# A change to a kernel

A Trainium2 kernel in raw Bass. Each change is traced through the code before it is run; then its result is given, and at the end why.

## The inputs

From the reference program:

~~~python
kernel_name = 'mk_adaln_ffn_d1_seqx_r2_e0f863'
~~~

The reference program's inputs, by name, type and shape:

~~~text
x: float32 [16, 512, 512]
itok_B_0_2: int32 [16]
L0_cond_W1: float32 [512, 128]
L0_cond_b1: float32 [128]
L0_cond_v: float32 [128]
L0_ffn_ln_gamma: float32 [512]
L0_ffn_ln_beta: float32 [512]
L0_ffn_fc1_q: int32 [512, 2048]
L0_ffn_fc1_scales: float32 [4, 2048]
L0_ffn_fc1_bias: float32 [2048]
L0_ffn_fc2_q: int32 [2048, 512]
L0_ffn_fc2_scales: float32 [16, 512]
L0_ffn_fc2_bias: float32 [512]
~~~

## The kernel

This version passes the check below.

~~~python
from contextlib import ExitStack
import concourse.bass as bass
from concourse import mybir
ALU = mybir.AluOpType
ACT = mybir.ActivationFunctionType
AX_X = mybir.AxisListType.X
F32 = mybir.dt.float32
F32R = mybir.dt.float32r
I32 = mybir.dt.int32
P = 128
Q = 32
NEG = -1e30
EPS = 1e-5
def build(nc, x, itok, cond_w, cond_b, cond_v, gamma, beta, fc1_q, fc1_s, fc1_b, fc2_q, fc2_s, fc2_b, out):
    B, S, D = x.shape
    F = fc1_q.shape[1]
    NJ = S // P
    ND = D // P
    NF = F // P
    NG = NF // ND
    assert tuple(cond_w.shape) == (D, P)
    assert S == 512 and D == 512 and NJ == 4 and ND == 4 and NF == 16 and B % 2 == 0
    SLOT = 544
    POOL_CONSTS = 7
    A_STEPS = 50
    with ExitStack() as ctx:
        def sb(name, shape, dt=F32):
            return ctx.enter_context(nc.sbuf_tensor(name, shape, dt))
        def sem(name):
            return ctx.enter_context(nc.semaphore(name))
        with ExitStack() as raw:
            q1, s1, q2, s2 = (raw.enter_context(nc.sbuf_tensor(name, shape, dt)) for name, shape, dt in (
                ("fc1_codes", [P, ND, F], I32), ("fc1_scaled", [P, ND, F], F32),
                ("fc2_codes", [P, NF, D], I32), ("fc2_scaled", [P, NF, D], F32)))
        w1_hi = sb("w1_hi", [P, ND, F], F32R)
        w1_lo = sb("w1_lo", [P, ND, F], F32R)
        w2_hi = sb("w2_hi", [P, NF, D], F32R)
        w2_lo = sb("w2_lo", [P, NF, D], F32R)
        wc_hi = sb("wc_hi", [P, ND, P], F32R)
        wc_lo = sb("wc_lo", [P, ND, P], F32R)
        hT_hi = sb("hT_hi", [P, ND, S], F32R)
        hT_lo = sb("hT_lo", [P, ND, S], F32R)
        xt = [sb(f"x{p}", [P, NJ, D]) for p in range(2)]
        scratch = sb("scratch", [P, NJ * SLOT])
        xs_hi = [sb(f"xs_hi{i}", [P, D], F32R) for i in range(2)]
        xs_lo = [sb(f"xs_lo{i}", [P, D], F32R) for i in range(2)]
        with ExitStack() as shared:
            h_f = [shared.enter_context(nc.sbuf_tensor(f"h_f{i}", [P, S], F32)) for i in range(2)]
        part_hi = sb("part_hi", [P, S], F32R)
        part_lo = sb("part_lo", [P, S], F32R)
        coef = sb("coef", [P, S], F32R)
        u_rows = sb("u_rows", [P, D], F32R)
        e_all = sb("e_all", [P, NJ, Q])
        y_f = [sb(f"y_f{i}", [P, S]) for i in range(2)]
        y_hi = [sb(f"y_hi{i}", [P, S], F32R) for i in range(2)]
        y_lo = [sb(f"y_lo{i}", [P, S], F32R) for i in range(2)]
        b2h = sb("b2h", [P, D])
        ident = sb("ident", [P, P])
        v_bc = sb("v_bc", [P, P])
        sgn = sb("sgn", [P, P])
        u_sums = sb("u_sums", [P, Q])
        ident_q = sb("ident_q", [P, Q])
        row_kind = sb("row_kind", [P, 4])
        sgn_blk = sb("sgn_blk", [P, NJ])
        pen_sel = sb("pen_sel", [P, NJ])
        pen_own = sb("pen_own", [P, NJ])
        ones = sb("ones", [P, Q])
        b1c = sb("b1c", [P, 1])
        v_col = sb("v_col", [P, 1])
        gam = sb("gam", [P, ND])
        bet = sb("bet", [P, ND])
        b1 = sb("b1", [P, NF])
        tok_i = sb("tok_i", [P, B], I32)
        tok = sb("tok", [P, B])
        is0 = sb("is0", [P, B])
        is1 = sb("is1", [P, B])
        row_i = sb("row_i", [P, NJ], I32)
        blk_i = sb("blk_i", [P, NJ], I32)
        blk_d = sb("blk_d", [P, NJ])
        part_i = sb("part_i", [P, 2], I32)
        part_f = sb("part_f", [P, 2])
        row_f = sb("row_f", [P, NJ])
        row_a = sb("row_a", [P, NJ])
        row_b = sb("row_b", [P, NJ])
        par = sb("par", [P, B, 8])
        cur = sb("cur", [P, 8])
        pen_p = sb("pen_p", [P, P])
        columns4 = sb("columns4", [P, 12 * NJ])
        taken = iter(range(12))
        def small():
            k = next(taken)
            return columns4[:, k * NJ:(k + 1) * NJ]
        pen_c = small()
        blk_max = small()
        s_col = small()
        e_arg = small()
        m_sel = small()
        m_col = sb("m_col", [P, 1])
        dcnt = small()
        c_row = small()
        stats = sb("stats", [P, NJ, 6])
        mv = sb("mv", [P, NJ, 2])
        ve = small()
        nt = small()
        rs_i = small()
        rstd = [small() for _ in range(2)]
        th = scratch[:, 0:S]
        sc_row = scratch[:, SLOT:SLOT + S]
        fwd = scratch[:, 2 * SLOT:2 * SLOT + S + 1]
        bwd = scratch[:, 3 * SLOT:3 * SLOT + S + 1]
        p_f = scratch[:, 2 * SLOT:2 * SLOT + S]
        c_f = scratch[:, 3 * SLOT:3 * SLOT + S]
        pooled = [scratch[:, J * SLOT:J * SLOT + D] for J in range(NJ)]
        wc_f = scratch[:, SLOT:SLOT + ND * P]
        def by_block(ap):
            return ap.rearrange("p (j n) -> p j n", j=NJ)
        def f32(ap):
            return ap.bitcast(F32)
        def bank(name):
            return ctx.enter_context(nc.psum_tensor(name, [P, 512], F32))
        z_ps = [bank(f"z_ps{r}") for r in range(NJ)]
        y_ps = [bank(f"y_ps{i}") for i in range(2)]
        a_ps = [bank(f"a_ps{i}") for i in range(2)]
        wc_in = sem("wc_in")
        cond_in = sem("cond_in")
        v_ready = sem("v_ready")
        const_in = sem("const_in")
        tok_in = sem("tok_in")
        bias_in = sem("bias_in")
        x_in = [[sem(f"x_in{p}_{J}") for J in range(NJ)] for p in range(2)]
        stored = [sem(f"stored{J}") for J in range(NJ)]
        pool_const = sem("pool_const")
        dve_const = sem("dve_const")
        dve_step = sem("dve_step")
        cond_ready = sem("cond_ready")
        w_in = [sem(f"w_in{g}") for g in range(2 * ND)]
        w_unit = [sem(f"w_unit{g}") for g in range(2 * ND)]
        xt_tr = sem("xt_tr")
        xt_hi = sem("xt_hi")
        xt_ready = sem("xt_ready")
        at_done = sem("at_done")
        tanh_done = sem("tanh_done")
        sc_mm = sem("sc_mm")
        sc_ready = sem("sc_ready")
        args_ready = sem("args_ready")
        exp_done = sem("exp_done")
        pc_ready = sem("pc_ready")
        xs_ready = sem("xs_ready")
        xs_used = sem("xs_used")
        usum_done = sem("usum_done")
        usum_ready = sem("usum_ready")
        dsum_done = sem("dsum_done")
        c_ready = sem("c_ready")
        u_done = sem("u_done")
        u_hi = sem("u_hi")
        u_ready = sem("u_ready")
        pz_done = sem("pz_done")
        pooled_done = sem("pooled_done")
        res_added = sem("res_added")
        bias_added = sem("bias_added")
        h_ready = sem("h_ready")
        h_tr = sem("h_tr")
        h_affine = sem("h_affine")
        hT_hi_done = sem("hT_hi_done")
        hT_done = sem("hT_done")
        fc1_done = sem("fc1_done")
        silu_done = sem("silu_done")
        yhi_done = sem("yhi_done")
        split_done = sem("split_done")
        fc2_done = sem("fc2_done")
        final_done = sem("final_done")
        last_rows = sem("last_rows")
        LAST = 2 * NF - 4
        PE_PLAN = {3: [("T", 0)], 4: [("AT", 0), ("T", 1)], 5: [("AT", 1), ("T", 2)], 6: [("AT", 2), ("T", 3)],
                   7: [("AT", 3)], 8: [("SC", 0)], 14: [("USUM", 0), ("U", 0)], 16: [("DSUM", 0)],
                   18: [("PZ", 0)], 19: [("PZ", 1)], 20: [("PZ", 2)], 21: [("PZ", 3)]}
        ACT_PLAN = {3: [("XT", 0)], 4: [("XT", 1)], 5: [("XT", 2)], 6: [("XT", 3)], 7: [("TANH", 0)],
                    8: [("SC", 0)], 12: [("EXP", 0)], 14: [("U", 0)], 18: [("PZ", 0)], 19: [("PZ", 1)],
                    20: [("PZ", 2)], 21: [("PZ", 3)]}
        DVE_PLAN = {3: [("XT", 0)], 4: [("XT", 1)], 5: [("XT", 2)], 6: [("XT", 3)], 7: [("PAR", 0)],
                    8: [("SCAN", 0)], 9: [("COLS", 0)], 10: [("ROWMAX", 0)], 11: [("ARGS", 0)], 12: [("XS", 0)],
                    13: [("PC", 0)], 14: [("USUM", 0)], 15: [("U", 0), ("XS", 1)], 16: [("DSUM", 0)],
                    18: [("LN", 0), ("XS", 2)], 19: [("LN", 1), ("XS", 3)], 20: [("LN", 2)], 21: [("LN", 3)],
                    22: [("RSTD", 0)], 23: [("H", 0)]}
        PE_FIRST = [("AT", 0), ("AT", 1), ("AT", 2), ("AT", 3), ("SC", 0), ("USUM", 0), ("U", 0), ("DSUM", 0),
                    ("PZ", 0), ("PZ", 1), ("PZ", 2), ("PZ", 3)]
        ACT_FIRST = [("XT", 0), ("XT", 1), ("XT", 2), ("XT", 3), ("TANH", 0), ("SC", 0), ("W", 0), ("EXP", 0), ("U", 0),
                     ("PZ", 0), ("PZ", 1), ("PZ", 2), ("W", ND), ("PZ", 3)]
        DVE_FIRST = [("XT", 0), ("XT", 1), ("XT", 2), ("XT", 3), ("PAR", 0), ("D", 0), ("SCAN", 0), ("COLS", 0),
                     ("ROWMAX", 0), ("ARGS", 0), ("XS", 0), ("XS", 1), ("USUM", 0), ("PC", 0), ("U", 0), ("DSUM", 0),
                     ("XS", 2), ("XS", 3), ("L", 0), ("LN", 0), ("D", ND), ("LN", 1), ("LN", 2), ("LN", 3),
                     ("RSTD", 0), ("H", 0), ("L", ND)]
        DVE_LATE = {0: [("D", 1)], 1: [("D", 5)], 2: [("L", 1)], 3: [("D", 2), ("L", 5)], 4: [("D", 6)], 5: [("L", 2)],
                    6: [("L", 6)], 15: [("D", 3)], 16: [("D", 7)], 17: [("L", 3)], 19: [("L", 7)]}
        ACT_LATE = {1: [1], 2: [5], 4: [2], 5: [6], 16: [3], 17: [7]}
        def is_first(a):
            return isinstance(a, int) and a == 0
        def is_last(b):
            return isinstance(b, int) and b == B - 1
        def xs_buffers(a, n):
            return (hT_hi[:, n, :], hT_lo[:, n, :]) if is_first(a) else (xs_hi[n % 2][:], xs_lo[n % 2][:])
        def xt_buffers(a, s):
            if is_first(a):
                return z_ps[s][:], hT_hi[:, s, :], hT_lo[:, s, :]
            return a_ps[0][:], part_hi[:], part_lo[:]
        def w_views(g):
            part = slice((g % ND) * NG, (g % ND + 1) * NG)
            if g < ND:
                cols = slice(part.start * P, part.stop * P)
                return tuple(t[:, :, cols] for t in (q1, s1, w1_hi, w1_lo))
            return tuple(t[:, part, :] for t in (q2, s2, w2_hi, w2_lo))
        block = ctx.enter_context(nc.Block())
        @block.sync
        def _(sp):
            x_dram = x.rearrange("b (j p) d -> (b j) p d", p=P)
            out_dram = out.rearrange("b (j p) d -> (b j) p d", p=P)
            def load_x(a, p):
                for J in range(NJ):
                    sp.dma_start(xt[p][:, J, :], x_dram[bass.ds(a * NJ + J, 1), :, :].rearrange("a p d -> p (a d)")).then_inc(x_in[p][J], 16)
            def store(b, p, J):
                sp.wait_ge(final_done, b * NJ + (J + 1))
                sp.dma_start(out_dram[bass.ds(b * NJ + J, 1), :, :].rearrange("a p d -> p (a d)"), xt[p][:, J, :]).then_inc(stored[J], 16)
            def load_w1(g):
                cols = slice(g * NG * P, (g + 1) * NG * P)
                sp.dma_start(q1[:, :, cols], fc1_q[:, cols].rearrange("(c p) f -> p c f", p=P)).then_inc(w_in[g], 16)
                sp.dma_start(s1[:, :, cols], fc1_s[:, cols].rearrange("(o k) f -> o k f", o=1).to_broadcast([P, ND, NG * P])).then_inc(w_in[g], 16)
            def load_w2(g):
                rows = slice(g * NG, (g + 1) * NG)
                sp.dma_start(q2[:, rows, :], fc2_q[g * NG * P:(g + 1) * NG * P, :].rearrange("(k p) d -> p k d", p=P)).then_inc(w_in[ND + g], 16)
                sp.dma_start(s2[:, rows, :], fc2_s[rows, :].rearrange("(o k) d -> o k d", o=1).to_broadcast([P, NG, D])).then_inc(w_in[ND + g], 16)
            load_x(0, 0)
            load_w1(0)
            load_w2(0)
            sp.dma_start(gam[:], gamma.rearrange("(c p) -> p c", p=P), allow_slow_non_contiguous=True).then_inc(const_in, 16)
            sp.dma_start(bet[:], beta.rearrange("(c p) -> p c", p=P), allow_slow_non_contiguous=True).then_inc(const_in, 16)
            sp.dma_start(b1[:], fc1_b.rearrange("(c p) -> p c", p=P), allow_slow_non_contiguous=True).then_inc(const_in, 16)
            sp.dma_start(b2h[:], fc2_b.rearrange("(o d) -> o d", o=1).to_broadcast([P, D])).then_inc(bias_in, 16)
            load_w1(1)
            load_w2(1)
            load_x(1, 1)
            for g in range(2, ND):
                load_w1(g)
                load_w2(g)
            def turn(b, p):
                for J in range(NJ):
                    store(b - 1, p, J)
                for J in range(NJ):
                    sp.wait_ge(stored[J], b * 16)
                    sp.dma_start(xt[p][:, J, :], x_dram[bass.ds((b + 1) * NJ + J, 1), :, :].rearrange("a p d -> p (a d)")).then_inc(x_in[p][J], 16)
            with sp.Fori(0, B // 2 - 1) as i:
                turn(i * 2 + 1, 0)
                turn(i * 2 + 2, 1)
            for b in (B - 2, B - 1):
                for J in range(NJ):
                    store(b, b % 2, J)
            for J in range(NJ):
                sp.wait_ge(stored[J], 16 * B)
        @block.gpsimd
        def _(pool):
            done = [0]
            def link(ins):
                done[0] += 1
                ins.then_inc(pool_const, 1)
                pool.wait_ge(pool_const, done[0])
            link(nc.gpsimd.iota(row_i[:], pattern=[[P, NJ]], base=0, channel_multiplier=1))
            link(nc.gpsimd.iota(blk_i[:], pattern=[[1, NJ]], base=0, channel_multiplier=0))
            link(nc.gpsimd.memset(ident[:], 0.0))
            link(nc.gpsimd.affine_select(out=ident[:], in_=ident[:], compare_op=ALU.not_equal, fill=1.0, base=0,
                                         pattern=[[-1, P]], channel_multiplier=1))
            link(nc.gpsimd.memset(sgn[:], 0.0))
            link(nc.gpsimd.affine_select(out=sgn[:], in_=sgn[:], compare_op=ALU.is_ge, fill=1.0, base=0,
                                         pattern=[[-1, P]], channel_multiplier=1))
            link(nc.gpsimd.affine_select(out=sgn[:], in_=sgn[:], compare_op=ALU.is_ge, fill=-1.0, base=0,
                                         pattern=[[1, P]], channel_multiplier=-1))
            assert done[0] == POOL_CONSTS
            def residual(a, p, J):
                pool.wait_ge(pooled_done, a * NJ + (J + 1))
                nc.gpsimd.tensor_tensor(xt[p][:, J, :], xt[p][:, J, :], pooled[J], ALU.add).then_inc(res_added, 1)
            def bias(a, p, J):
                pool.wait_ge(res_added, a * NJ + (J + 1))
                if J == 0:
                    pool.wait_ge(h_ready, a * NJ + NJ)
                nc.gpsimd.tensor_tensor(xt[p][:, J, :], xt[p][:, J, :], b2h[:], ALU.add).then_inc(bias_added, 1)
            def stage_a(a, p):
                for J in range(NJ):
                    residual(a, p, J)
                for J in range(NJ):
                    bias(a, p, J)
            pool.wait_ge(bias_in, 16)
            link(nc.gpsimd.tensor_scalar(b2h[:], b2h[:], 0.5, None, ALU.mult))
            stage_a(0, 0)
            with pool.Fori(0, B // 2 - 1) as i:
                stage_a(i * 2 + 1, 1)
                stage_a(i * 2 + 2, 0)
            stage_a(B - 1, 1)
        @block.scalar
        def _(act):
            act.dma_start(wc_f.rearrange("p (c a) -> p c a", c=ND), cond_w.rearrange("(c p) a -> p c a", p=P)).then_inc(wc_in, 16)
            act.dma_start(tok_i[:], itok.rearrange("(o d) -> o d", o=1).to_broadcast([P, B])).then_inc(tok_in, 16)
            act.dma_start(v_col[:], cond_v.rearrange("(p o) -> p o", o=1)).then_inc(cond_in, 16)
            act.dma_start(b1c[:], cond_b.rearrange("(p o) -> p o", o=1)).then_inc(cond_in, 16)
            def copy(o, i):
                return nc.scalar.activation(o, i, ACT.Copy)
            def xt_hi_part(a, s):
                act.wait_ge(xt_tr, a * NJ + (s + 1))
                if s >= 1 and not is_first(a):
                    act.wait_ge(at_done, a * NJ + s)
                bank, hi, _ = xt_buffers(a, s)
                copy(hi, bank).then_inc(xt_hi, 1)
            def tanh(a, _):
                if is_first(a):
                    act.wait_ge(cond_in, 16 * 2)
                act.wait_ge(at_done, a * NJ + NJ)
                nc.scalar.activation(th, a_ps[1][:], ACT.Tanh, bias=b1c[:, 0:1]).then_inc(tanh_done, 1)
            def scores(a, _):
                act.wait_ge(sc_mm, a + 1)
                copy(sc_row, a_ps[0][:]).then_inc(sc_ready, 1)
            def exps(a, _):
                act.wait_ge(args_ready, a + 1)
                nc.scalar.activation(e_all[:, :, 0:3], e_arg[:].rearrange("p (j o) -> p j o", o=1).to_broadcast([P, NJ, 3]),
                                     ACT.Exp).then_inc(exp_done, 1)
                nc.scalar.activation(c_f, c_f, ACT.Exp, bias=m_col[:, 0:1]).then_inc(exp_done, 1)
                for J in range(NJ):
                    blk = p_f[:, J * P:(J + 1) * P]
                    nc.scalar.activation(blk, blk, ACT.Exp, bias=s_col[:, J:J + 1]).then_inc(exp_done, 1)
            def u_hi_part(a, _):
                act.wait_ge(u_done, a + 1)
                copy(u_rows[:], a_ps[0][:]).then_inc(u_hi, 1)
            def pool_rows(a, J):
                if J == 0:
                    act.wait_ge(c_ready, a + 1)
                act.wait_ge(pz_done, a * NJ + (J + 1))
                nc.scalar.activation(pooled[J], a_ps[J % 2][:], ACT.Copy, scale=c_row[:, J:J + 1]).then_inc(pooled_done, 1)
            def h_scaled(a, c):
                act.wait_ge(h_tr, a * ND + (c + 1))
                if c >= 2:
                    act.wait_ge(hT_done, a * ND + (c - 1))
                nc.scalar.activation(h_f[c % 2][:], a_ps[c % 2][:], ACT.Identity, bias=bet[:, c:c + 1],
                                     scale=gam[:, c:c + 1]).then_inc(h_affine, 1)
            steps = {"XT": xt_hi_part, "TANH": tanh, "SC": scores, "EXP": exps, "U": u_hi_part, "PZ": pool_rows}
            def silu(b, k):
                act.wait_ge(fc1_done, b * NF + (k + 1))
                if k >= 2 or not is_first(b):
                    act.wait_ge(split_done, b * NF + (k - 1))
                nc.scalar.activation(y_f[k % 2][:], y_ps[k % 2][:], ACT.Silu, bias=b1[:, k:k + 1]).then_inc(silu_done, 1)
            def w_hi_part(g):
                _, wf, hi, _ = w_views(g)
                act.wait_ge(w_unit[g], 1)
                nc.scalar.activation(hi, wf, ACT.Copy, scale=1.0 if g < ND else 0.5).then_inc(w_unit[g], 1)
            def ffn(b, with_a, first=False):
                for k in range(2):
                    silu(b, k)
                for h in range(LAST):
                    if h % 2 == 0:
                        silu(b, h // 2 + 2)
                    if first:
                        for g in ACT_LATE.get(h, []):
                            w_hi_part(g)
                    if with_a:
                        for name, n in ACT_PLAN.get(h, []):
                            steps[name](b + 1, n)
                if with_a:
                    for c in range(ND):
                        h_scaled(b + 1, c)
            for name, n in ACT_FIRST:
                if name == "W":
                    w_hi_part(n)
                else:
                    steps[name](0, n)
            act.wait_ge(const_in, 16 * 3)
            for c in range(ND):
                h_scaled(0, c)
            ffn(0, True, True)
            ffn(1, True)
            with act.Fori(1, B // 2 - 1) as i:
                ffn(i * 2, True)
                ffn(i * 2 + 1, True)
            ffn(B - 2, True)
            ffn(B - 1, False)
        @block.vector
        def _(dve):
            v = nc.vector
            done = [0]
            def link(ins):
                done[0] += 1
                ins.then_inc(dve_const, 1)
                dve.wait_ge(dve_const, done[0])
            link(v.memset(e_all[:], 0.0))
            link(v.memset(ones[:], 1.0))
            dve.wait_ge(pool_const, 2)
            link(v.tensor_scalar(part_i[:, 0:1], row_i[:, 0:1], 5, None, ALU.logical_shift_right))
            link(v.tensor_scalar(part_i[:, 1:2], row_i[:, 0:1], Q - 1, None, ALU.bitwise_and))
            link(v.tensor_copy(part_f[:], part_i[:]))
            for kind, row, value in ((1, 2, -1.0), (2, 1, -1.0), (3, 0, 1.0)):
                link(v.tensor_scalar(row_kind[:, kind:kind + 1], part_f[:, 1:2], float(row), value, ALU.is_equal, ALU.mult))
            link(v.tensor_copy(blk_d[:], blk_i[:]))
            link(v.tensor_scalar(blk_d[:], blk_d[:], part_f[:, 0:1], None, ALU.subtract))
            link(v.tensor_scalar(sgn_blk[:], blk_d[:], 1.0, -1.0, ALU.min, ALU.max))
            link(v.tensor_scalar(pen_sel[:], blk_d[:], 0.0, NEG, ALU.not_equal, ALU.mult))
            link(v.tensor_scalar(pen_own[:], blk_d[:], 0.0, NEG, ALU.is_equal, ALU.mult))
            link(v.tensor_copy(row_f[:], row_i[:]))
            link(v.tensor_scalar(row_a[:], row_f[:], float(S - 2), None, ALU.subtract))
            link(v.tensor_scalar(row_b[:], row_f[:], -1.0, 1.0, ALU.mult, ALU.add))
            dve.wait_ge(wc_in, 16)
            wc_flat = [t[:].rearrange("p c a -> p (c a)") for t in (wc_hi, wc_lo)]
            link(v.tensor_copy(wc_flat[0], wc_f))
            v.tensor_tensor(wc_flat[1], wc_f, f32(wc_flat[0]), ALU.subtract).then_inc(cond_ready, 1)
            def token_params():
                dve.wait_ge(cond_in, 16 * 2)
                v.tensor_copy(v_bc[:], v_col[:, 0:1].to_broadcast([P, P])).then_inc(v_ready, 1)
                dve.wait_ge(tok_in, 16)
                link(v.tensor_copy(tok[:], tok_i[:]))
                link(v.tensor_scalar(is0[:], tok[:], 0.0, None, ALU.is_equal))
                link(v.tensor_scalar(is1[:], tok[:], 1.0, None, ALU.is_equal))
                link(v.tensor_tensor(par[:, :, 0], is1[:], is0[:], ALU.subtract))
                link(v.tensor_scalar(par[:, :, 1], tok[:], 0.0, NEG, ALU.not_equal, ALU.mult))
                link(v.tensor_scalar(par[:, :, 2], tok[:], 1.0, NEG, ALU.not_equal, ALU.mult))
                link(v.tensor_scalar(par[:, :, 3], par[:, :, 0], 0.0, NEG, ALU.not_equal, ALU.mult))
                for J in range(NJ):
                    cnt = par[:, :, 4 + J]
                    link(v.tensor_scalar(cnt, is0[:], row_a[:, J:J + 1], float(S - 1), ALU.mult, ALU.add))
                    link(v.scalar_tensor_tensor(cnt, is1[:], row_b[:, J:J + 1], cnt, ALU.mult, ALU.add))
                dve.wait_ge(pool_const, POOL_CONSTS)
                link(v.tensor_reduce(ident_q[:], ident[:].rearrange("p (q n) -> p n q", n=Q), AX_X, ALU.add))
            class Chain:
                def __init__(self, a):
                    self.base, self.n = a * A_STEPS, 0
                def count(self, ins):
                    self.n += 1
                    ins.then_inc(dve_step, 1)
                def wait(self):
                    dve.wait_ge(dve_step, self.base + self.n)
                def __call__(self, ins):
                    self.count(ins)
                    self.wait()
            def xt_lo_part(a, s, p, ch):
                dve.wait_ge(xt_hi, a * NJ + (s + 1))
                bank, hi, lo = xt_buffers(a, s)
                v.tensor_tensor(lo, bank, f32(hi), ALU.subtract).then_inc(xt_ready, 1)
            def split_x(a, n, p, ch):
                dve.wait_ge(x_in[p][n], a * 8 + (16 - 8 * p))
                if is_first(a):
                    dve.wait_ge(at_done, NJ)
                else:
                    dve.wait_ge(xs_used, a * NJ + (n - 1))
                hi, lo = xs_buffers(a, n)
                ch(v.tensor_copy(hi, xt[p][:, n, :]))
                v.tensor_tensor(lo, xt[p][:, n, :], f32(hi), ALU.subtract).then_inc(xs_ready, 1)
            def params(a, _, p, ch):
                flat = par[:].rearrange("p b k -> p (b k)")
                ch(v.tensor_copy(cur[:], flat[:, bass.ds(a * 8, 8)]))
                ch(v.tensor_scalar(pen_p[:], sgn[:], cur[:, 0:1], NEG, ALU.is_equal, ALU.mult))
                ch(v.tensor_scalar(pen_c[:], sgn_blk[:], cur[:, 0:1], NEG, ALU.is_equal, ALU.mult))
                ch(v.tensor_tensor(pen_c[:], pen_c[:], pen_own[:], ALU.min))
            def scans(a, _, p, ch):
                dve.wait_ge(sc_ready, a + 1)
                ch(v.memset(fwd[:, 0:1], NEG))
                ch(v.memset(bwd[:, S:S + 1], NEG))
                ch(v.tensor_tensor_scan(fwd[:, 1:S + 1], sc_row, sc_row, NEG, ALU.max, ALU.max))
                ch(v.tensor_tensor_scan(bwd[:, 0:S][:, ::-1], sc_row[:, ::-1], sc_row[:, ::-1], NEG, ALU.max, ALU.max))
            def columns(a, _, p, ch):
                ch(v.tensor_reduce(blk_max[:], by_block(sc_row), AX_X, ALU.max))
                ch(v.tensor_tensor(by_block(th), by_block(sc_row), ident[:].rearrange("p (o n) -> p o n", o=1).to_broadcast([P, NJ, P]), ALU.mult))
                ch(v.tensor_reduce(s_col[:], by_block(th), AX_X, ALU.add))
                ch(v.tensor_tensor(e_arg[:], s_col[:], blk_max[:], ALU.subtract))
                ch(v.tensor_tensor(m_sel[:], blk_max[:], pen_sel[:], ALU.add))
                ch(v.tensor_reduce(m_col[:], m_sel[:], AX_X, ALU.max))
            def row_max(a, _, p, ch):
                ch(v.tensor_tensor(th, fwd[:, 0:S], bwd[:, 1:S + 1], ALU.max))
                ch(v.tensor_scalar(sc_row, fwd[:, 1:S + 1], cur[:, 1:2], None, ALU.add))
                ch(v.scalar_tensor_tensor(sc_row, bwd[:, 0:S], cur[:, 2:3], sc_row, ALU.add, ALU.max))
                ch(v.scalar_tensor_tensor(sc_row, th, cur[:, 3:4], sc_row, ALU.add, ALU.max))
            def exp_args(a, _, p, ch):
                ch(v.tensor_tensor(by_block(p_f), pen_p[:].rearrange("p (o n) -> p o n", o=1).to_broadcast([P, NJ, P]), by_block(sc_row), ALU.subtract))
                v.tensor_tensor(by_block(c_f), pen_c[:].rearrange("p (n o) -> p n o", o=1).to_broadcast([P, NJ, P]), by_block(sc_row),
                                ALU.subtract).then_inc(args_ready, 1)
            def split_pc(a, _, p, ch):
                dve.wait_ge(exp_done, a * 6 + 6)
                ch(v.tensor_copy(part_hi[:], p_f))
                ch(v.tensor_tensor(part_lo[:], p_f, f32(part_hi[:]), ALU.subtract))
                ch(v.tensor_copy(coef[:], c_f))
                v.scalar_tensor_tensor(coef[:], f32(coef[:]), row_kind[:, 1:2], c_f, ALU.mult, ALU.add).then_inc(pc_ready, 1)
            def move_usum(a, _, p, ch):
                dve.wait_ge(usum_done, a + 1)
                v.tensor_scalar(u_sums[:], a_ps[1][:, 0:1].to_broadcast([P, Q]), row_kind[:, 3:4], None, ALU.mult).then_inc(usum_ready, 1)
            def row_scale(a, _, p, ch):
                dve.wait_ge(dsum_done, a + 1)
                ch(v.tensor_tensor(by_block(th[:, 0:P]), by_block(a_ps[1][:, 0:P]),
                                   ident_q[:].rearrange("p (o n) -> p o n", o=1).to_broadcast([P, NJ, Q]), ALU.mult))
                ch(v.tensor_reduce(dcnt[:], by_block(th[:, 0:P]), AX_X, ALU.add))
                ch(v.tensor_tensor(dcnt[:], dcnt[:], cur[:, 4:4 + NJ], ALU.mult))
                v.reciprocal(c_row[:], dcnt[:]).then_inc(c_ready, 1)
            def split_u(a, _, p, ch):
                dve.wait_ge(u_hi, a + 1)
                v.scalar_tensor_tensor(u_rows[:], f32(u_rows[:]), row_kind[:, 2:3], a_ps[0][:], ALU.mult, ALU.add).then_inc(u_ready, 1)
            def row_stats(a, J, p, ch):
                dve.wait_ge(pooled_done, a * NJ + (J + 1))
                ch(v.bn_stats(stats[:, J, :], pooled[J]))
            def row_rstd(a, _, p, ch):
                ch.count(v.memset(ve[:], EPS))
                for J in range(NJ):
                    ch.count(v.bn_aggr(mv[:, J, :], stats[:, J, :]))
                ch.wait()
                ch(v.tensor_tensor(ve[:], mv[:, :, 1], ve[:], ALU.add))
                ch(v.tensor_scalar(rs_i[:].bitcast(I32), ve[:].bitcast(I32), 1, None, ALU.logical_shift_right))
                ch(v.tensor_scalar(rstd[0][:].bitcast(I32), rs_i[:].bitcast(I32), -1.0, float(0x5f3759df), ALU.mult, ALU.add))
                for n in range(3):
                    y, new = rstd[n % 2], rstd[(n + 1) % 2]
                    ch(v.tensor_tensor(nt[:], y[:], y[:], ALU.mult))
                    ch(v.scalar_tensor_tensor(nt[:], nt[:], -0.5, ve[:], ALU.mult, ALU.mult))
                    ch(v.scalar_tensor_tensor(new[:], nt[:], 1.5, y[:], ALU.add, ALU.mult))
            def normalise(a, _, p, ch):
                for J in range(NJ):
                    dve.wait_ge(res_added, a * NJ + (J + 1))
                    v.tensor_scalar(pooled[J], pooled[J], mv[:, J, 0:1], rstd[1][:, J:J + 1], ALU.subtract,
                                    ALU.mult).then_inc(h_ready, 1)
            def split_h(a, c):
                dve.wait_ge(h_affine, a * ND + (c + 1))
                if c == 0 and not is_first(a):
                    dve.wait_ge(fc1_done, a * NF)
                f = h_f[c % 2][:]
                v.tensor_copy(hT_hi[:, c, :], f).then_inc(hT_hi_done, 1)
                dve.wait_ge(hT_hi_done, a * ND + (c + 1))
                v.tensor_tensor(hT_lo[:, c, :], f, f32(hT_hi[:, c, :]), ALU.subtract).then_inc(hT_done, 1)
            steps = {"XT": xt_lo_part, "PAR": params, "SCAN": scans, "COLS": columns, "ROWMAX": row_max,
                     "ARGS": exp_args, "PC": split_pc, "USUM": move_usum, "DSUM": row_scale,
                     "XS": split_x, "U": split_u, "LN": row_stats, "RSTD": row_rstd, "H": normalise}
            def dequantise(g):
                q, sc, _, _ = w_views(g)
                dve.wait_ge(w_in[g], 32)
                v.scalar_tensor_tensor(sc, q, -128.0, sc, ALU.add, ALU.mult).then_inc(w_unit[g], 1)
            def w_lo_part(g):
                _, wf, hi, lo = w_views(g)
                dve.wait_ge(w_unit[g], 2)
                if g < ND:
                    v.tensor_tensor(lo, wf, f32(hi), ALU.subtract).then_inc(w_unit[g], 1)
                else:
                    v.scalar_tensor_tensor(lo, wf, 0.5, f32(hi), ALU.mult, ALU.subtract).then_inc(w_unit[g], 1)
            def split_y(b, k):
                dve.wait_ge(silu_done, b * NF + (k + 1))
                if k >= 2 or not is_first(b):
                    dve.wait_ge(fc2_done, b * NF + (k - 1))
                v.tensor_copy(y_hi[k % 2][:], y_f[k % 2][:]).then_inc(yhi_done, 1)
                dve.wait_ge(yhi_done, b * NF + (k + 1))
                v.tensor_tensor(y_lo[k % 2][:], y_f[k % 2][:], f32(y_hi[k % 2][:]), ALU.subtract).then_inc(split_done, 1)
            def finish(b, p):
                if not is_last(b):
                    dve.wait_ge(fc2_done, b * NF + NF)
                for r in range(NJ):
                    if is_last(b):
                        dve.wait_ge(last_rows, r + 1)
                    dve.wait_ge(bias_added, b * NJ + (r + 1))
                    v.tensor_tensor(xt[p][:, r, :], z_ps[r][:], xt[p][:, r, :], ALU.add).then_inc(final_done, 1)
            def ffn(b, p, with_a, first=False):
                ch = Chain(b + 1)
                split_y(b, 0)
                for h in range(LAST + 1):
                    if h % 2 == 0:
                        split_y(b, h // 2 + 1)
                    if first:
                        for name, g in DVE_LATE.get(h, []):
                            if name == "D":
                                dequantise(g)
                            else:
                                w_lo_part(g)
                    if with_a:
                        for name, n in DVE_PLAN.get(h, []):
                            steps[name](b + 1, n, 1 - p, ch)
                if with_a:
                    assert ch.n == A_STEPS, ch.n
                    for c in range(ND):
                        split_h(b + 1, c)
                finish(b, p)
            ch = Chain(0)
            for name, n in DVE_FIRST:
                if name == "D":
                    dequantise(n)
                elif name == "L":
                    w_lo_part(n)
                else:
                    if name == "PAR":
                        token_params()
                    steps[name](0, n, 0, ch)
            for c in range(ND):
                split_h(0, c)
            ffn(0, 0, True, True)
            ffn(1, 1, True)
            with dve.Fori(1, B // 2 - 1) as i:
                ffn(i * 2, 0, True)
                ffn(i * 2 + 1, 1, True)
            ffn(B - 2, 0, True)
            ffn(B - 1, 1, False)
        @block.tensor
        def _(pe):
            mm = nc.tensor.matmul
            def transpose_x(a, s, p):
                if s == 0:
                    for J in range(NJ):
                        pe.wait_ge(x_in[p][J], a * 8 + (16 - 8 * p))
                if s >= 1:
                    pe.wait_ge(xt_ready, a * NJ + s)
                bank = xt_buffers(a, s)[0]
                for J in range(NJ):
                    last = nc.tensor.transpose(bank[:, J * P:(J + 1) * P], xt[p][:, J, s * P:(s + 1) * P], ident[:])
                last.then_inc(xt_tr, 1)
            def transpose_first_x():
                for J in range(NJ):
                    pe.wait_ge(x_in[0][J], 16)
                    for s in range(ND):
                        last = nc.tensor.transpose(xt_buffers(0, s)[0][:, J * P:(J + 1) * P], xt[0][:, J, s * P:(s + 1) * P], ident[:])
                        if J == NJ - 1:
                            last.then_inc(xt_tr, 1)
            def project(a, s, p):
                pe.wait_ge(xt_ready, a * NJ + (s + 1))
                if s == 0 and is_first(a):
                    pe.wait_ge(cond_ready, 1)
                o = a_ps[1][:]
                _, hi, lo = xt_buffers(a, s)
                mm(o, wc_hi[:, s, :], hi, start=(s == 0), stop=False)
                mm(o, wc_hi[:, s, :], lo, start=False, stop=False)
                mm(o, wc_lo[:, s, :], hi, start=False, stop=(s == ND - 1)).then_inc(at_done, 1)
            def scores(a, _, p):
                pe.wait_ge(tanh_done, a + 1)
                if is_first(a):
                    pe.wait_ge(v_ready, 1)
                mm(a_ps[0][:], v_bc[:], th, start=True, stop=True).then_inc(sc_mm, 1)
            def quadrant(q):
                return slice(q * Q, (q + 1) * Q), dict(tile_position=(0, q * Q))
            def u_sum(a, _, p):
                pe.wait_ge(exp_done, a * 6 + 1)
                for L in range(NJ):
                    rows, place = quadrant(L)
                    last = mm(a_ps[0][rows, :], e_all[:, L, :], xt[p][:, L, :], start=True, stop=True, **place)
                last.then_inc(u_done, 1)
            def e_sums(a, _, p):
                pe.wait_ge(exp_done, a * 6 + 1)
                for L in range(NJ):
                    rows, place = quadrant(L)
                    last = mm(a_ps[1][rows, 0:2], e_all[:, L, :], ones[:, 0:2], start=True, stop=True, **place)
                last.then_inc(usum_done, 1)
            def p_sums(a, _, p):
                pe.wait_ge(exp_done, a * 6 + 6)
                pe.wait_ge(usum_ready, a + 1)
                for n, (left, right) in enumerate(((ones, p_f), (u_sums, c_f))):
                    for q in range(P // Q):
                        rows, place = quadrant(q)
                        last = mm(by_block(a_ps[1][rows, 0:P]), left[:], by_block(right)[:, :, rows],
                                  start=(n == 0), stop=(n == 1), **place)
                last.then_inc(dsum_done, 1)
            def pool_block(a, J, p):
                o, cols = a_ps[J % 2][:], slice(J * P, (J + 1) * P)
                if J == 0:
                    pe.wait_ge(pc_ready, a + 1)
                    pe.wait_ge(u_ready, a + 1)
                elif J == 1:
                    pe.wait_ge(c_ready, a + 1)
                else:
                    pe.wait_ge(pooled_done, a * NJ + (J - 1))
                pe.wait_ge(xs_ready, a * NJ + (J + 1))
                hi, lo = xs_buffers(a, J)
                mm(o, part_hi[:, cols], hi, start=True, stop=False)
                mm(o, part_hi[:, cols], lo, start=False, stop=False)
                mm(o, part_lo[:, cols], hi, start=False, stop=False).then_inc(xs_used, 1)
                mm(o, coef[:, cols], u_rows[:], start=False, stop=True).then_inc(pz_done, 1)
            def transpose_h(a, c):
                if c == 0:
                    pe.wait_ge(h_ready, a * NJ + NJ)
                if c >= 2:
                    pe.wait_ge(h_affine, a * ND + (c - 1))
                for J in range(NJ):
                    last = nc.tensor.transpose(a_ps[c % 2][:, J * P:(J + 1) * P], pooled[J][:, c * P:(c + 1) * P], ident[:])
                last.then_inc(h_tr, 1)
            steps = {"T": transpose_x, "AT": project, "SC": scores, "U": u_sum, "USUM": e_sums, "DSUM": p_sums,
                     "PZ": pool_block}
            def fc1(b, k):
                if k >= 2 or not is_first(b):
                    pe.wait_ge(silu_done, b * NF + (k - 1))
                if is_first(b) and k % NG == 0:
                    pe.wait_ge(w_unit[k // NG], 3)
                o, cols = y_ps[k % 2][:], slice(k * P, (k + 1) * P)
                for c in range(ND):
                    if k == 0:
                        pe.wait_ge(hT_done, b * ND + (c + 1))
                    mm(o, w1_hi[:, c, cols], hT_hi[:, c, :], start=(c == 0), stop=False)
                    mm(o, w1_hi[:, c, cols], hT_lo[:, c, :], start=False, stop=False)
                    last = mm(o, w1_lo[:, c, cols], hT_hi[:, c, :], start=False, stop=(c == ND - 1))
                last.then_inc(fc1_done, 1)
            def fc2(b, k):
                if is_first(b) and k % NG == 0:
                    pe.wait_ge(w_unit[ND + k // NG], 3)
                pe.wait_ge(split_done, b * NF + (k + 1))
                if k == 0 and not is_first(b):
                    pe.wait_ge(final_done, b * NJ)
                for r in range(NJ):
                    rows = slice(r * P, (r + 1) * P)
                    mm(z_ps[r][:], y_hi[k % 2][:, rows], w2_hi[:, k, :], start=(k == 0), stop=False)
                    mm(z_ps[r][:], y_hi[k % 2][:, rows], w2_lo[:, k, :], start=False, stop=False)
                    last = mm(z_ps[r][:], y_lo[k % 2][:, rows], w2_hi[:, k, :], start=False, stop=(k == NF - 1))
                    if is_last(b) and k == NF - 1:
                        last.then_inc(last_rows, 1)
                if not (is_last(b) and k == NF - 1):
                    last.then_inc(fc2_done, 1)
            def ffn(b, p, with_a):
                for h in range(LAST):
                    if h % 2 == 0:
                        fc1(b, h // 2 + 2)
                    else:
                        fc2(b, h // 2)
                    if with_a:
                        for name, n in PE_PLAN.get(h, []):
                            steps[name](b + 1, n, 1 - p)
                if with_a:
                    transpose_h(b + 1, 0)
                    transpose_h(b + 1, 1)
                fc2(b, NF - 2)
                if with_a:
                    transpose_h(b + 1, 2)
                    transpose_h(b + 1, 3)
                fc2(b, NF - 1)
                if with_a:
                    fc1(b + 1, 0)
                    fc1(b + 1, 1)
            pe.wait_ge(pool_const, 4)
            transpose_first_x()
            for name, n in PE_FIRST:
                steps[name](0, n, 0)
            for c in range(ND):
                transpose_h(0, c)
            fc1(0, 0)
            fc1(0, 1)
            ffn(0, 0, True)
            ffn(1, 1, True)
            with pe.Fori(1, B // 2 - 1) as i:
                ffn(i * 2, 0, True)
                ffn(i * 2 + 1, 1, True)
            ffn(B - 2, 0, True)
            ffn(B - 1, 1, False)
_INS = ['x', 'itok_B_0_2', 'L0_cond_W1', 'L0_cond_b1', 'L0_cond_v', 'L0_ffn_ln_gamma', 'L0_ffn_ln_beta',
        'L0_ffn_fc1_q', 'L0_ffn_fc1_scales', 'L0_ffn_fc1_bias', 'L0_ffn_fc2_q', 'L0_ffn_fc2_scales',
        'L0_ffn_fc2_bias']
def kernel(**inputs):
    import numpy as _np
    import concourse.bacc as _bacc
    from concourse import mybir as _mybir
    from concourse.bass_utils import run_bass_kernel_spmd as _run
    nc = _bacc.Bacc("TRN2", target_bir_lowering=False, num_devices=1)
    arrays, args = {}, []
    for name in _INS:
        a = _np.ascontiguousarray(inputs[name])
        arrays[f"in_{name}_dram"] = a
        args.append(nc.dram_tensor(f"in_{name}_dram", a.shape, _mybir.dt.from_np(a.dtype), kind="ExternalInput").ap())
    shape = arrays["in_x_dram"].shape
    args.append(nc.dram_tensor("out_0_dram", shape, _mybir.dt.float32, kind="ExternalOutput").ap())
    build(nc, *args)
    r = _run(nc, [arrays], core_ids=[0])
    return r.results[0]["out_0_dram"]
~~~

## The check

Each version is built for the chip and then run in the instruction-level simulator with its race detector on. The run must end, and the outputs must be finite and agree with the reference within bounds. A version can fail by a data race, a semaphore race, a deadlock, NaN or inf, wrong values, a read of memory that it has not written, or a refusal by the build. The simulator fills memory that was never written with NaN and refuses most reads of bytes that still belong to an earlier tile. The race detector takes semaphore waits and drains, with what follows from them, as order. Queue order serves between TensorE's matmuls and transposes, except in the row-tile case below; on another engine it does not order a compute instruction's write after an earlier compute instruction's read, whatever the distance. It also counts as data races, when nothing orders them, two engines on one PSUM bank and 32-partition quadrant, reads included; two matmuls from different row tiles of one tiling mode into one bank and quadrant; and two Pool instructions in which different Q7 cores both read or both write the same 16 partitions, the cores being counted from each operand's start partition. A wait on an engine's compute instruction covers its earlier compute instructions. Most reads of SBUF or PSUM bytes last written under another tensor's name are refused, padding included.

## Change 1, to the kernel above

~~~diff
--- before.py
+++ after.py
@@ -42,6 +42,8 @@
         hT_lo = sb("hT_lo", [P, ND, S], F32R)
         xt = [sb(f"x{p}", [P, NJ, D]) for p in range(2)]
         scratch = sb("scratch", [P, NJ * SLOT])
+        with ExitStack() as early:
+            x_cols = [early.enter_context(nc.sbuf_tensor(f"x_cols{s}", [P, S], F32)) for s in range(ND)]
         xs_hi = [sb(f"xs_hi{i}", [P, D], F32R) for i in range(2)]
         xs_lo = [sb(f"xs_lo{i}", [P, D], F32R) for i in range(2)]
         with ExitStack() as shared:
@@ -111,6 +113,7 @@
         p_f = scratch[:, 2 * SLOT:2 * SLOT + S]
         c_f = scratch[:, 3 * SLOT:3 * SLOT + S]
         pooled = [scratch[:, J * SLOT:J * SLOT + D] for J in range(NJ)]
+        xt_rows = [scratch[:, s * SLOT:s * SLOT + S] for s in range(ND)]
         wc_f = scratch[:, SLOT:SLOT + ND * P]
         def by_block(ap):
             return ap.rearrange("p (j n) -> p j n", j=NJ)
@@ -136,6 +139,8 @@
         w_in = [sem(f"w_in{g}") for g in range(2 * ND)]
         w_unit = [sem(f"w_unit{g}") for g in range(2 * ND)]
         xt_tr = sem("xt_tr")
+        cols_in = [sem(f"cols_in{s}") for s in range(ND)]
+        turned = sem("turned")
         xt_hi = sem("xt_hi")
         xt_ready = sem("xt_ready")
         at_done = sem("at_done")
@@ -171,13 +176,13 @@
         final_done = sem("final_done")
         last_rows = sem("last_rows")
         LAST = 2 * NF - 4
-        PE_PLAN = {3: [("T", 0)], 4: [("AT", 0), ("T", 1)], 5: [("AT", 1), ("T", 2)], 6: [("AT", 2), ("T", 3)],
-                   7: [("AT", 3)], 8: [("SC", 0)], 14: [("USUM", 0), ("U", 0)], 16: [("DSUM", 0)],
+        PE_PLAN = {4: [("AT", 0)], 5: [("AT", 1)], 6: [("AT", 2)], 7: [("AT", 3)], 8: [("SC", 0)], 14: [("USUM", 0), ("U", 0)], 16: [("DSUM", 0)],
                    18: [("PZ", 0)], 19: [("PZ", 1)], 20: [("PZ", 2)], 21: [("PZ", 3)]}
         ACT_PLAN = {3: [("XT", 0)], 4: [("XT", 1)], 5: [("XT", 2)], 6: [("XT", 3)], 7: [("TANH", 0)],
                     8: [("SC", 0)], 12: [("EXP", 0)], 14: [("U", 0)], 18: [("PZ", 0)], 19: [("PZ", 1)],
                     20: [("PZ", 2)], 21: [("PZ", 3)]}
-        DVE_PLAN = {3: [("XT", 0)], 4: [("XT", 1)], 5: [("XT", 2)], 6: [("XT", 3)], 7: [("PAR", 0)],
+        DVE_PLAN = {2: [("TURN", 0)], 3: [("TURN", 1), ("XT", 0)], 4: [("TURN", 2), ("XT", 1)],
+                    5: [("TURN", 3), ("XT", 2)], 6: [("XT", 3)], 7: [("PAR", 0)],
                     8: [("SCAN", 0)], 9: [("COLS", 0)], 10: [("ROWMAX", 0)], 11: [("ARGS", 0)], 12: [("XS", 0)],
                     13: [("PC", 0)], 14: [("USUM", 0)], 15: [("U", 0), ("XS", 1)], 16: [("DSUM", 0)],
                     18: [("LN", 0), ("XS", 2)], 19: [("LN", 1), ("XS", 3)], 20: [("LN", 2)], 21: [("LN", 3)],
@@ -202,7 +207,8 @@
         def xt_buffers(a, s):
             if is_first(a):
                 return z_ps[s][:], hT_hi[:, s, :], hT_lo[:, s, :]
-            return a_ps[0][:], part_hi[:], part_lo[:]
+            hi, lo = ((part_hi, part_lo), (coef, u_rows))[s % 2]
+            return xt_rows[s], hi[:], lo[:]
         def w_views(g):
             part = slice((g % ND) * NG, (g % ND + 1) * NG)
             if g < ND:
@@ -217,6 +223,13 @@
             def load_x(a, p):
                 for J in range(NJ):
                     sp.dma_start(xt[p][:, J, :], x_dram[bass.ds(a * NJ + J, 1), :, :].rearrange("a p d -> p (a d)")).then_inc(x_in[p][J], 16)
+            x_split = x.rearrange("b (i q) d -> b q i d", q=Q)
+            def load_columns(a):
+                for s in range(ND):
+                    for j in range(P // Q):
+                        cols = slice(s * P + j * Q, s * P + (j + 1) * Q)
+                        sp.dma_start(x_cols[s][j * Q:(j + 1) * Q, :].rearrange("q (i d) -> q i d", d=Q),
+                                     x_split[bass.ds(a, 1), :, :, cols].rearrange("a q i d -> q (a i) d")).then_inc(cols_in[s], 16)
             def store(b, p, J):
                 sp.wait_ge(final_done, b * NJ + (J + 1))
                 sp.dma_start(out_dram[bass.ds(b * NJ + J, 1), :, :].rearrange("a p d -> p (a d)"), xt[p][:, J, :]).then_inc(stored[J], 16)
@@ -238,10 +251,13 @@
             load_w1(1)
             load_w2(1)
             load_x(1, 1)
+            load_columns(1)
             for g in range(2, ND):
                 load_w1(g)
                 load_w2(g)
             def turn(b, p):
+                sp.wait_ge(xs_used, (b + 1) * NJ)
+                load_columns(b + 1)
                 for J in range(NJ):
                     store(b - 1, p, J)
                 for J in range(NJ):
@@ -302,11 +318,14 @@
             def copy(o, i):
                 return nc.scalar.activation(o, i, ACT.Copy)
             def xt_hi_part(a, s):
-                act.wait_ge(xt_tr, a * NJ + (s + 1))
-                if s >= 1 and not is_first(a):
-                    act.wait_ge(at_done, a * NJ + s)
-                bank, hi, _ = xt_buffers(a, s)
-                copy(hi, bank).then_inc(xt_hi, 1)
+                if is_first(a):
+                    act.wait_ge(xt_tr, s + 1)
+                else:
+                    act.wait_ge(turned, (a - 1) * ND + (s + 1))
+                    if s >= 2:
+                        act.wait_ge(at_done, a * NJ + (s - 1))
+                whole, hi, _ = xt_buffers(a, s)
+                copy(hi, whole).then_inc(xt_hi, 1)
             def tanh(a, _):
                 if is_first(a):
                     act.wait_ge(cond_in, 16 * 2)
@@ -433,10 +452,15 @@
                 def __call__(self, ins):
                     self.count(ins)
                     self.wait()
+            def turn_columns(a, s, p, ch):
+                if s == 0:
+                    dve.wait_ge(h_tr, a * ND)
+                dve.wait_ge(cols_in[s], a * 64)
+                v.transpose(xt_rows[s], x_cols[s][:]).then_inc(turned, 1)
             def xt_lo_part(a, s, p, ch):
                 dve.wait_ge(xt_hi, a * NJ + (s + 1))
-                bank, hi, lo = xt_buffers(a, s)
-                v.tensor_tensor(lo, bank, f32(hi), ALU.subtract).then_inc(xt_ready, 1)
+                whole, hi, lo = xt_buffers(a, s)
+                v.tensor_tensor(lo, whole, f32(hi), ALU.subtract).then_inc(xt_ready, 1)
             def split_x(a, n, p, ch):
                 dve.wait_ge(x_in[p][n], a * 8 + (16 - 8 * p))
                 if is_first(a):
@@ -522,7 +546,7 @@
                 v.tensor_copy(hT_hi[:, c, :], f).then_inc(hT_hi_done, 1)
                 dve.wait_ge(hT_hi_done, a * ND + (c + 1))
                 v.tensor_tensor(hT_lo[:, c, :], f, f32(hT_hi[:, c, :]), ALU.subtract).then_inc(hT_done, 1)
-            steps = {"XT": xt_lo_part, "PAR": params, "SCAN": scans, "COLS": columns, "ROWMAX": row_max,
+            steps = {"TURN": turn_columns, "XT": xt_lo_part, "PAR": params, "SCAN": scans, "COLS": columns, "ROWMAX": row_max,
                      "ARGS": exp_args, "PC": split_pc, "USUM": move_usum, "DSUM": row_scale,
                      "XS": split_x, "U": split_u, "LN": row_stats, "RSTD": row_rstd, "H": normalise}
             def dequantise(g):
@@ -593,16 +617,6 @@
         @block.tensor
         def _(pe):
             mm = nc.tensor.matmul
-            def transpose_x(a, s, p):
-                if s == 0:
-                    for J in range(NJ):
-                        pe.wait_ge(x_in[p][J], a * 8 + (16 - 8 * p))
-                if s >= 1:
-                    pe.wait_ge(xt_ready, a * NJ + s)
-                bank = xt_buffers(a, s)[0]
-                for J in range(NJ):
-                    last = nc.tensor.transpose(bank[:, J * P:(J + 1) * P], xt[p][:, J, s * P:(s + 1) * P], ident[:])
-                last.then_inc(xt_tr, 1)
             def transpose_first_x():
                 for J in range(NJ):
                     pe.wait_ge(x_in[0][J], 16)
@@ -630,6 +644,7 @@
                 pe.wait_ge(exp_done, a * 6 + 1)
                 for L in range(NJ):
                     rows, place = quadrant(L)
+                    pe.wait_ge(x_in[p][L], a * 8 + (16 - 8 * p))
                     last = mm(a_ps[0][rows, :], e_all[:, L, :], xt[p][:, L, :], start=True, stop=True, **place)
                 last.then_inc(u_done, 1)
             def e_sums(a, _, p):
@@ -670,7 +685,7 @@
                 for J in range(NJ):
                     last = nc.tensor.transpose(a_ps[c % 2][:, J * P:(J + 1) * P], pooled[J][:, c * P:(c + 1) * P], ident[:])
                 last.then_inc(h_tr, 1)
-            steps = {"T": transpose_x, "AT": project, "SC": scores, "U": u_sum, "USUM": e_sums, "DSUM": p_sums,
+            steps = {"AT": project, "SC": scores, "U": u_sum, "USUM": e_sums, "DSUM": p_sums,
                      "PZ": pool_block}
             def fc1(b, k):
                 if k >= 2 or not is_first(b):
~~~

### Trace

1. The diff, in order.
- Allocation: `x_cols0..3`, each [128, 512] F32, opened and closed just before `xs_hi`/`xs_lo`.
- Views: `xt_rows[s]`, the four scratch slots.
- Semaphores: `cols_in0..3` and `turned`.
- Plans: "T" leaves PE; "TURN" enters DVE at h = 2..5.
- `xt_buffers` for a > 0: the source moves from `a_ps[0]` to scratch, and the split pairs alternate between (part_hi, part_lo) and (coef, u_rows).
- SP: `load_columns(1)` at the start, and `load_columns(b + 1)` in `turn`, behind a wait on `xs_used`.
- ACT: `xt_hi_part` waits on `turned` and on a looser `at_done`.
- DVE: `turn_columns` is new.
- PE: `transpose_x` goes, and `u_sum` gains waits on `x_in`.

2. Space and aliasing. Each `x_cols` is 512 x 4 = 2048 bytes per partition, four of them 8 KiB. The stack closes at once, and `xs_hi0, xs_hi1, xs_lo0, xs_lo1` (4 x 2048) take the same bytes, as `w1_hi` takes those of the closed `raw` stack. The total does not grow. The names do differ, so every read must follow a write under its own name. `x_cols[s]` is filled by DMA before TURN reads it, and `xs_*` is written by `split_x` before PE reads it. Item 0 uses hT for xs, so the early `load_columns(1)` meets no user of those bytes.

3. Do the indices give x transposed? `x_split` maps row i*32+q to (q, i). The DMA for (s, j) writes x_cols[s][32j+q, 32i+d] = x[a, 32i+q, 128s+32j+d], with i in 0..15. The Trainium skill (VectorE, the three transpose paths) says the DVE transposes each 32x32 block on its own. Block (j, i) becomes out[32j+d, 32i+q] = x[32i+q, 128s+32j+d]. Partition is then the feature inside chunk s and the column is the sequence row, exactly what the PE transpose made. Both dims divide by 32, and source and destination are SBUF F32. Values only move.

4. DMA legality. The destination is 32 partitions in dim 0, then (16, 32) inside the row. The source is (q, (a i), d): a has size 1 and its stride 512*512 equals 16 times the i stride 32*512, so the merge holds. The last dim is contiguous, 128 bytes, giving 512 short runs per DMA, far under the descriptor limit. Slow but legal.

5. `cols_in[s]` counts. Four DMAs per s at 16 give 64 per item; item 1 waits for 64, item 2 for 128, item B-1 for 64(B-1). `turn(b)` covers b = 1..B-2, so columns 2..B-1 are loaded once each. Can item a+1's increments help item a's wait? They are issued after `sp.wait_ge(xs_used, (b + 1) * NJ)`, i.e. after `pool_block(b, 3)`. That needs `xs_ready` from a DVE instruction behind all TURNs of item b. So the earlier wait has passed, and only the full count is used.

6. Overwriting x_cols/xs bytes by DMA. At `turn(1)`, `xs_used` >= 8: items 0 and 1 have made 4 increments each. All PE reads of xs for item 1 are complete, and the DVE's reads of xs and of x_cols precede them through `xs_ready`. The other direction: XS 0 at h=12 writes `xs_hi0` and `xs_lo0`, the bytes of x_cols 0 and 2. TURN finished at h=5, and the chain waits of PAR on `dve_step` cover those earlier DVE reads. Ordered both ways.

7. Scratch slots written by TURN. Previous users: `pooled` of item a-1, read by PE `transpose_h`, by Pool `residual` and by DVE `row_stats` and `normalise`. TURN 0 waits for `h_tr` >= 4a, the count after item a-1's fourth transpose; `normalise` had waited on `res_added` and PE on `h_ready`. TURN 1..3 follow that wait in the DVE stream. For a=1 the count is 4, reached in the prologue.

8. After TURN, ACT writes `th` over slot 0. Are both readers of xt_rows[0] done? `tanh` waits for `at_done` 4a+4; PE got there through `xt_ready` 4a+4, each DVE subtract of which had waited on `xt_hi`. ACT's and DVE's reads of all four slots are covered. `sc_row`, `fwd` and `bwd` come later still.

9. Split buffers. s=0 writes part_hi, whose bytes also held h_f[0]. `turned` covers the DVE's `split_h` reads, and its `h_tr` wait covers PE's pool blocks, last readers of part, coef and u_rows. The DVE's part_lo write over h_f[1] waits on `xt_hi`, which comes from ACT behind `turned`, so its own earlier reads are included. s=1 uses coef/u_rows. s=2 reuses part behind `at_done` 4a+1, i.e. project 0 complete; s=3 reuses coef behind 4a+2, project 1 complete. The later writers `split_pc` and `u_hi_part` come after `tanh`, which saw 4a+4.

10. DVE read after write: `xt_lo_part` reads xt_rows[s] and hi[s] after `xt_hi`, behind ACT's wait for `turned` 4(a-1)+s+1. For a=1 these are 1..4, for a=2 5..8. Both SBUF inputs start at partition 0, so no cross-quadrant case arises.

11. PSUM after losing "T". Project writes `a_ps[1]` at h=4, last read by ACT's `h_scaled(a-1, 3)`; `xt_ready` follows `xt_hi`, issued by ACT afterwards. `scores` writes `a_ps[0]` after `tanh_done`, which covers `h_scaled(a-1, 2)`; the DVE read in `split_u(a-1)` is older and covered by `xt_ready`. No bank is shared in time.

12. Waits lost with `transpose_x`. It held PE's waits on `x_in`, and PE's only remaining read of xt is `u_sum`, now with `x_in[p][L]` >= 8a+16-8p: item 1 gives 16, item 2 gives 32, item 3 gives 32. Pool's `residual` reads xt[J] behind `pooled_done`, `pz_done` and `xs_ready`, where DVE had waited for `x_in`. `xt_tr` now serves item 0 only, 1..4, with the matching ACT wait `s + 1`.

13. Is there a cycle? DVE h=3 XT 0 needs ACT h=3, which needs TURN 0 at DVE h=2. ACT h=5 XT 2 needs PE AT 0 at h=4, which needs DVE h=3. DVE h=5 XT 2 needs ACT h=5. ACT h=6: silu(5) needs PE fc1(5) at h=6, which follows AT 1 at h=5, fed by DVE XT 1 at h=4. ACT XT 3 needs AT 1. DVE h=6 follows, then AT 3 at PE h=7. The late weight work in the first pass is fed from equal or earlier steps (D 2 at DVE h=3, W 2 at ACT h=4, L 2 at DVE h=5), with the DMAs independent of compute. Acyclic.

14. SP: `turn(b)` first waits for item b's pool blocks, which run in PE's `ffn(b-1)`. Those need x of item b, loaded in `turn(b-1)` (or at the start), and columns of b, likewise. The stores of b-1 come after that phase anyway. The last trip, b = B-2, loads columns B-1 for `ffn(B-2)`. No hang.

15. Step counter: `turn_columns` increments `turned`, not `dve_step`, so `ch.n == 50` stands. `(a - 1) * ND` is an ordinary expression for a loop value.

16. Weighing. No fault was found. The riskiest new access is the column DMA into bytes shared with `xs_hi`/`xs_lo`; `sp.wait_ge(xs_used, (b + 1) * NJ)` closes it, with the chain waits of PAR for the opposite direction. Remaining doubt is the builder's handling of a 128x512 fp32 `v.transpose`, on which the printed lines show nothing contrary. The forecast is a pass.

Verdict before the run: it passes the check (chance of passing: 86 in 100).

### Result

The version passed the check. It also gave the right result on a Trainium2 chip.

## Why change 1 passed

A near version failed with a data race:

~~~text
RaceCondition: Single-core race (core 0)
READ(x0) without proper synchronization with prior op WRITE(x0) that updates x_in0_0 to 32, but this READ only waited on x_in0_0 >= 16. The prior op is SDMA packets on HWDGE queue of SP (qSPDynamicHW) engines 0,1,2,3,4,5,6,7,8,9,10,11,12,13,14,15 (#64 on engine 0).
Prior Instruction I-231 :  SP DMACopy out=[dt.float32@x0_set:[[2048, 128], [1, 512]], R64[SP_bcreg0_lo:SP_bcreg0_hi]] in=[dt.float32@in_x_dram_set:R[SP_tmp_229][[512, 128], [1, 512]], R64[SP_bcreg0_lo:SP_bcreg0_hi]] queue=qSPDynamicHW mode=Copy oob_is_err=True cce_op=AluOpType.bypass single_packet=False ant_dge_precooked=True  update:S[x_in0_0]+=16
[cut]
~~~

From that version to this one:

~~~diff
--- before.py
+++ after.py
@@ -645,4 +645,5 @@
                 for L in range(NJ):
                     rows, place = quadrant(L)
+                    pe.wait_ge(x_in[p][L], a * 8 + (16 - 8 * p))
                     last = mm(a_ps[0][rows, :], e_all[:, L, :], xt[p][:, L, :], start=True, stop=True, **place)
                 last.then_inc(u_done, 1)
~~~

The easiest place to break was PE's read of `xt` in `u_sum`. In the passing kernel `transpose_x` waited on all four `x_in[p][J]` before it, and `u_sum` relied on those waits. Change 1 removes `transpose_x`. The other wait in `u_sum`, `exp_done`, leads back through ACT to DVE's `ARGS`, which stands before `XS`, where DVE first waits on `x_in`. So it brings no wait on `x_in` for the rows of item 2.

The line `pe.wait_ge(x_in[p][L], a * 8 + (16 - 8 * p))` replaces the lost waits. For item 2 it asks 2*8 + 16 = 32.

The near version differs only by lacking that line. Its message reports a read of `x0` that had waited only for `x_in0_0 >= 16`, where the load raises it to 32. The 16 is the wait in `transpose_first_x`. The reader is likely the `u_sum` matmul of item 2.

Item 1 was not named first. Likely its rows, issued before `load_columns(1)`, were covered by the `cols_in` waits, while `turn` issues item 2's columns before its rows.

The rule comes from the check's text and the message: a read of DMA data needs a wait for the full increment, or other waits or a drain from which the load's completion follows. The DMA page of the Trainium skill agrees that only the full count means all data landed.

The new shared buffers hold through `xs_used`, `h_tr`, `turned` and `at_done`.

The trace in hindsight. The forecast was right, and step 12 decided it: it listed the waits lost with `transpose_x` and recounted their replacement as 16, 32 and 32 for items 1, 2 and 3.

Step 12 has one false clause, "PE's only remaining read of xt is `u_sum`": `transpose_first_x` also reads `xt[0]`, for item 0, behind its own `pe.wait_ge(x_in[0][J], 16)`.

Step 16 left open how the builder handles the 128x512 fp32 `v.transpose`. The pass in the simulator settles that it builds and gives the right blocks there, and the separate chip run gave the right result too. Step 16 ranked the column DMA as riskiest. The near run shows that the wait in `u_sum` was essential; dropping the `xs_used` wait was not run.

To carry over. When a change removes a block that waited on a DMA semaphore, find each later read on that engine that relied on the wait, and check that it now waits for the full count of its own item's load, or stands behind other waits or a drain from which that load's completion follows.
